# A change to a kernel

A Trainium2 kernel in raw Bass. Each change is traced through the code before it is run; then its result is given, and at the end why.

## The inputs

From the reference program:

~~~python
kernel_name = 'mk_early_fusion_d2_tok_img1024_r4_4190af'
~~~

The reference program's inputs, by name, type and shape:

~~~text
x: float32 [16, 3, 96, 96]
txt: float32 [16, 77, 256]
L0_tok_W: float32 [768, 256]
L0_tok_b: float32 [256]
L0_tok_cls_token: float32 [1, 1, 256]
L0_attn_Wqkv: float32 [256, 768]
L0_attn_bqkv: float32 [768]
L0_attn_Wproj: float32 [256, 256]
L0_attn_bproj: float32 [256]
L0_ffn_W1: float32 [8, 256, 1024]
L0_ffn_b1: float32 [8, 1024]
L0_ffn_W2: float32 [8, 1024, 256]
L0_ffn_b2: float32 [8, 256]
L0_ffn_Wr: float32 [256, 8]
L0_ffn_br: float32 [8]
L1_attn_qkv_w: float32 [256, 256]
L1_attn_temp: float32 [16, 1]
L1_attn_out_w: float32 [256, 256]
L1_attn_out_b: float32 [256]
L1_ffn_weight: float32 [256, 256]
L1_ffn_bias: float32 [256]
L1_ffn_so_conv_w: float32 [64, 4]
L1_ffn_so_conv_b: float32 [64]
L1_ffn_so_gamma: float32 [64]
L1_ffn_so_beta: float32 [64]
L1_ffn_so_lin_w: float32 [256, 64]
L1_ffn_so_lin_b: float32 [256]
L1_ffn_si_conv_w: float32 [64, 4]
L1_ffn_si_conv_b: float32 [64]
L1_ffn_si_gamma: float32 [64]
L1_ffn_si_beta: float32 [64]
L1_ffn_si_lin_w: float32 [256, 64]
L1_ffn_si_lin_b: float32 [256]
~~~

## The kernel

This version passes the check below. Parts that the changes do not touch are left out, as marked.

~~~python
from contextlib import ExitStack
import concourse.bass as bass
from concourse import mybir
F32 = mybir.dt.float32
BF16 = mybir.dt.bfloat16
ALU = mybir.AluOpType
ACT = mybir.ActivationFunctionType
AX = mybir.AxisListType
B = 16
T = 114
NP = 36
C = 256
KT = C // 128
PK = 768 // 128
GB = 4
G = B // GB
GT = GB * T
NH, HD = 16, 16
HQ = 4
NQ = NH // HQ
# ... lines 21 to 35 left out
def early_fusion(nc: bass.Bass, patches, h_base, tok_w, wkv, wq, bkv, bq, wproj, bproj, mask4, ident,
                 w1, b1, w2, b2, wr, br, route_consts, tssa_w, temp, head_of, head_to, out_w, out_b,
                 conv_col, conv_mask, conv_b, gamma, beta, lin_w, lin_b, ffn_w, ffn_bias, out):
    with ExitStack() as ctx:
        def sb(name, shape, dt=F32):
            return ctx.enter_context(nc.sbuf_tensor(name, shape, dt))
        def sem(name):
            return ctx.enter_context(nc.semaphore(name))
        bank = [ctx.enter_context(nc.psum_tensor(f"bank{i}", [128, 512], F32)) for i in range(8)]
        x_rows = nc.dram_tensor("x_rows", (B * T + 128, ROW), F32, kind="Internal").ap()
        h_rows = nc.dram_tensor("h_rows", (B * T + 128, C), F32, kind="Internal").ap()
        H = sb("h", [T, B, C])
        ID = sb("identity", [128, 128])
        EP = sb("eps", [128, 1])
        ONE = sb("ones_row", [1, 128])
        XN = sb("x_normed", [T, GB, C])
        XT = sb("x_normed_T", [128, KT, GT])
        ST = sb("ln_stats", [T, B, 6])
        MV = sb("ln_mean_var", [T, B, 2])
        SD = sb("ln_std", [T, B])
        RS = sb("ln_rstd", [T, B])
        h_loaded = sem("h_loaded")
        consts_loaded = sem("consts_loaded")
        const_set = sem("const_set")
        waited = sem("waited")
        def finish_norm(stage):
            stats_made, std_made, aggregated = (sem(f"{stage}_{n}") for n in ("stats", "std", "aggr"))
            def on_vector(dve):
                for b in range(B):
                    ins = dve.bn_aggr(MV[:, b, :], ST[:, b, :])
                ins.then_inc(aggregated, 1)
                dve.wait_ge(std_made, 1)
                dve.reciprocal(RS[:, :], SD[:, :]).then_inc(stats_made, 1)
                dve.wait_ge(stats_made, 1)
            def on_scalar(act):
                act.wait_ge(aggregated, 1)
                act.activation(SD[:, :], MV[:, :, 1], ACT.Sqrt, bias=EP[0:T, :]).then_inc(std_made, 1)
            return on_vector, on_scalar
        with ExitStack() as p1:
            PT = p1.enter_context(nc.sbuf_tensor("patches_T", [128, GB // 2, PK, 128], F32))
            TW = p1.enter_context(nc.sbuf_tensor("tok_w", [128, PK, C], F32))
            patches_loaded, tok_w_loaded = sem("patches_loaded"), sem("tok_w_loaded")
            tok_in_psum, tok_added = sem("tok_in_psum"), sem("tok_added")
            with nc.Block() as block:
                @block.sync
                def _(sp):
                    sp.dma_start(TW[:], tok_w).then_inc(tok_w_loaded, 16)
                    sp.dma_start(H[:], h_base).then_inc(h_loaded, 16)
                    sp.dma_start(ID[:], ident).then_inc(consts_loaded, 16)
                    sp.dma_start(PT[:], patches[0]).then_inc(patches_loaded, 16)
                    with sp.Fori(1, G) as g:
                        sp.wait_ge(tok_in_psum, g * 2)
                        sp.dma_start(PT[:], patches[bass.ds(g, 1)].rearrange("a p q k m -> (a p) q k m")).then_inc(patches_loaded, 16)
                @block.tensor
                def _(pe):
                    pe.wait_ge(tok_w_loaded, 16)
                    with pe.Fori(0, G) as g:
                        pe.wait_ge(patches_loaded, g * 16 + 16)
                        for q in range(2):
                            pe.wait_ge(tok_added, g * GB + 2 * q + 1)
                            for k in range(PK):
                                mm = pe.matmul(bank[q][:, 0:C], PT[:, q, k, :], TW[:, k, :], start=k == 0, stop=k == PK - 1)
                            mm.then_inc(tok_in_psum, 1)
                @block.vector
                def _(dve):
# ... lines 101 to 103 left out
                    with dve.Fori(0, G) as g:
                        for q in range(2):
                            dve.wait_ge(tok_in_psum, g * 2 + q + 1)
                            for j in range(2):
                                b = g * GB + 2 * q + j
                                rows = H[0:NP + 1, bass.ds(b, 1), :].rearrange("p a c -> p (a c)")
                                dve.tensor_tensor(rows, bank[q][64 * j:64 * j + NP + 1, 0:C], rows, ALU.add).then_inc(tok_added, 1)
                        dve.wait_ge(tok_added, g * GB + GB + 3)
                        for j in range(GB):
                            b = g * GB + j
                            dve.bn_stats(ST[:, bass.ds(b, 1), :].rearrange("p a c -> p (a c)"),
                                         H[:, bass.ds(b, 1), :].rearrange("p a c -> p (a c)")).then_inc(const_set, 1)
                    dve.wait_ge(const_set, B)
        def after(eng, signal, value):
            eng.wait_ge(signal, value)
            eng.sem_inc(waited, 1)
        def normalise(dve, g, xn_ready):
            for j in range(GB):
                b = g * GB + j
                dve.tensor_scalar(XN[:, j, :], H[:, bass.ds(b, 1), :].rearrange("p a c -> p (a c)"),
                                  MV[:, bass.ds(b, 1), 0], RS[:, bass.ds(b, 1)],
                                  ALU.subtract, ALU.mult).then_inc(xn_ready, 1)
        def row(t, b):
            return t[:, bass.ds(b, 1), :].rearrange("p a c -> p (a c)")
        with ExitStack() as p2:
            def psb(name, shape, dt=F32):
                return p2.enter_context(nc.sbuf_tensor(name, shape, dt))
            WKV = psb("wkv", [128, KT, NH * 32])
            WQ = psb("wq", [128, KT, NH * 32])
            BKV = psb("bkv", [128, NH])
            BQ = psb("bq", [128, NH])
            WP = psb("wproj", [128, KT, C])
            BP = psb("bproj", [T, C])
# ... lines 137 to 145 stand in the diff
            YT = psb("y_T", [128, 2, GT])
# ... lines 147 to 180 stand in the diff
                    def move_probs(g, q, b):
                        n = 4 * q + b
# ... lines 183 to 223 stand in the diff
                        s = bank[b][0:T, 0:GT].rearrange("p (h s) -> p h s", h=HQ)
                        dve.tensor_reduce(MX[:, b, :], s, AX.X, ALU.max).then_inc(max_made, 1)
                        if q >= 2:
                            dve.wait_ge(pT_in_psum, g * 16 + 4 * (q - 2) + b + 1)
                        dve.wait_ge(max_made, n)
                        dve.tensor_tensor(PR[:, q % 2, b, :].rearrange("p (h s) -> p h s", h=HQ), s,
                                          MX[:, b, :].rearrange("p (h a) -> p h a", a=1).to_broadcast([T, HQ, T]),
                                          ALU.subtract).then_inc(s_shifted, 1)
                    def norm_y(g, q):
# ... lines 233 to 277 stand in the diff
                            for b in range(GB):
                                mm = pe.matmul(bank[b][0:T, h * T:h * T + T], Q[32 * b:32 * b + HD, r:r + T],
# ... lines 280 to 358 stand in the diff
            XG = psb("moe_rows", [T, B, ROW])
            KEEPB = psb("kept_bf", [T, E, B], BF16)
            W1 = psb("w1", [128, 2, KT, HID])
            W2 = psb("w2", [128, 2, HT, C])
            B1 = psb("b1", [128, 2, HT])
            RC = psb("route_consts", [128, RCOLS])
            IDX = psb("token_of_slot", [128, E, NBLK], I32)
            TB = psb("expert_counts", [1, 3 * E], I32)
            iota1, thr, pidx, pad, negpad, bidx, reset, tri = (RC[:, a:b] for a, b in zip(RAT[:-1], RAT[1:]))
            wld = [sem(f"experts_loaded{i}") for i in range(2)]
            def load_expert(sp, e, s):
                for dst, src in ((W1[:, s], w1), (W2[:, s], w2), (B1[:, s], b1)):
                    src = src[e] if isinstance(e, int) else src[bass.ds(e, 1)]
                    if not isinstance(e, int):
                        src = src.rearrange("a p k n -> (a p) k n") if len(src.shape) == 4 else src.rearrange("a p k -> (a p) k")
                    sp.dma_start(dst, src).then_inc(wld[s], 16)
            with ExitStack() as p3a:
                def psb(name, shape, dt=F32):
                    return p3a.enter_context(nc.sbuf_tensor(name, shape, dt))
                WR = psb("wr", [128, KT, E])
                BR = psb("br", [E, 1])
                B2 = psb("b2", [E, C])
                LT = psb("logits_T", [E, GT])
                LG = psb("logits", [T, GB, E])
                M8 = psb("logits_sorted", [T, GB, E])
                KEEP = psb("kept", [T, GB, E])
                EX = psb("gate_exp", [T, GB, E])
                SM = psb("gate_sum", [T, GB])
                GT8 = psb("gates", [T, GB, E])
                GTT = psb("gates_T", [E, GT])
                ZR = psb("zero_rows", [128, ROW])
                ld = sem("router_loaded")
                xn_ready, xnT_in_psum, xnT_ready = sem("m_xn"), sem("m_xnT_psum"), sem("m_xnT")
                lT_in_psum, lT_ready, l_in_psum = sem("lT_psum"), sem("lT"), sem("l_psum")
                gate, gate_exp, gT_in_psum, gT_ready = sem("gate"), sem("gate_exp_made"), sem("gT_psum"), sem("gT")
                bias_in_psum, bias_added = sem("b2_psum"), sem("b2_added")
                x_copied, zeros_set, rows_stored = sem("x_copied"), sem("zeros_set"), sem("rows_stored")
                on_vector, on_scalar = finish_norm("ln2")
                with nc.Block() as block:
                    @block.sync
                    def _(sp):
                        for dst, src in ((WR, wr), (BR, br), (B2, b2), (RC, route_consts)):
                            sp.dma_start(dst[:], src).then_inc(ld, 16)
# ... lines 402 to 406 left out
                        with sp.Fori(0, G) as g:
                            four = bass.ds(g * GB, GB)
# ... lines 409 to 411 left out
                            sp.wait_ge(bias_added, g * GB + 2 * GB)
                            sp.dma_start(h_rows[0:B * T, :].rearrange("(b t) c -> t b c", t=T)[:, four, :], H[:, four, :]).then_inc(rows_stored, 16)
                        sp.wait_ge(rows_stored, 16 * (2 + 2 * G))
                    @block.gpsimd
                    def _(pool):
                        pool.memset(ZR[:], 0.0).then_inc(zeros_set, 1)
                        with pool.Fori(0, G) as g:
                            after(pool, xn_ready, g * GB + GB)
                            pool.tensor_copy(XG[:, bass.ds(g * GB, GB), 0:C], XN[:]).then_inc(x_copied, 1)
                    @block.scalar
                    def _(act):
                        on_scalar(act)
                        act.wait_ge(ld, 64)
                        with act.Fori(0, G) as g:
                            for k in range(KT):
                                act.wait_ge(xnT_in_psum, g * KT + k + 1)
                                act.activation(XT[:, k, :], bank[4 + k][:, 0:GT], ACT.Copy).then_inc(xnT_ready, 1)
                            act.wait_ge(lT_in_psum, g + 1)
                            act.activation(LT[:], bank[0][0:E, 0:GT], ACT.Identity, bias=BR[:]).then_inc(lT_ready, 1)
# ... lines 431 to 433 left out
                            act.activation(GTT[:], bank[2][0:E, 0:GT], ACT.Copy).then_inc(gT_ready, 1)
                    @block.vector
                    def _(dve):
                        on_vector(dve)
                        dve.sem_inc(bias_added, GB)
                        with dve.Fori(0, G) as g:
                            four = bass.ds(g * GB, GB)
                            normalise(dve, g, xn_ready)
                            dve.wait_ge(l_in_psum, g + 1)
                            dve.tensor_copy(LG[:], bank[1][0:T, 0:GB * E].rearrange("p (b e) -> p b e", e=E)).then_inc(gate, 1)
                            after(dve, gate, g * 7 + 1)
# ... lines 445 to 448 left out
                            second = M8[:, :, 1:2].to_broadcast([T, GB, E])
                            dve.tensor_tensor(KEEPB[:, :, four].rearrange("p e b -> p b e"), LG[:], second, ALU.is_ge)
                            dve.tensor_tensor(KEEP[:], LG[:], second, ALU.is_ge)
                            dve.tensor_tensor(EX[:], LG[:], M8[:, :, 0:1].to_broadcast([T, GB, E]), ALU.subtract).then_inc(gate, 1)
                            dve.wait_ge(gate_exp, g + 1)
                            dve.tensor_tensor(EX[:], EX[:], KEEP[:], ALU.mult).then_inc(gate, 1)
                            dve.wait_ge(gate, g * 7 + 4)
                            dve.tensor_reduce(SM[:], EX[:], AX.X, ALU.add).then_inc(gate, 1)
# ... lines 457 to 459 left out
                            inv = SM[:].rearrange("p (b a) -> p b a", a=1).to_broadcast([T, GB, E])
                            dve.tensor_tensor(XG[:, four, C:C + E], EX[:], inv, ALU.mult)
                            dve.tensor_tensor(GT8[:], EX[:], inv, ALU.mult).then_inc(gate, 1)
                            for j in range(GB):
                                b = g * GB + j
                                dve.wait_ge(bias_in_psum, g * GB + j + 1)
                                dve.tensor_tensor(row(H, b), bank[3 + 4 * (j % 2)][0:T, 0:C], row(H, b), ALU.add).then_inc(bias_added, 1)
                            dve.wait_ge(x_copied, g + 1)
                        dve.wait_ge(gate, 7 * G)
                        dve.wait_ge(bias_added, B + GB)
                    @block.tensor
                    def _(pe):
                        pe.wait_ge(ld, 64)
                        with pe.Fori(0, G) as g:
                            pe.wait_ge(xn_ready, g * GB + GB)
                            for k in range(KT):
                                for b in range(GB):
                                    mm = pe.transpose(bank[4 + k][:, b * T:b * T + T], XN[:, b, k * 128:k * 128 + 128], ID[0:T, 0:T])
                                mm.then_inc(xnT_in_psum, 1)
                            pe.wait_ge(xnT_ready, g * KT + KT)
                            for k in range(KT):
                                mm = pe.matmul(bank[0][0:E, 0:GT], WR[:, k, :], XT[:, k, :], start=k == 0, stop=k == KT - 1)
                            mm.then_inc(lT_in_psum, 1)
                            after(pe, lT_ready, g + 1)
                            for b in range(GB):
                                mm = pe.transpose(bank[1][0:T, b * E:b * E + E], LT[:, b * T:b * T + T], ID[0:E, 0:E])
                            mm.then_inc(l_in_psum, 1)
                            pe.wait_ge(gate, g * 7 + 7)
                            for b in range(GB):
                                mm = pe.transpose(bank[2][0:E, b * T:b * T + T], GT8[:, b, :], ID[0:T, 0:T])
                            mm.then_inc(gT_in_psum, 1)
                            pe.wait_ge(gT_ready, g + 1)
                            for b in range(GB):
                                pe.wait_ge(bias_added, g * GB + b + GB - 1)
                                pe.matmul(bank[3 + 4 * (b % 2)][0:T, 0:C], GTT[:, b * T:b * T + T], B2[:, :], start=True, stop=True).then_inc(bias_in_psum, 1)
            with ExitStack() as p3b:
                def psb(name, shape, dt=F32):
                    return p3b.enter_context(nc.sbuf_tensor(name, shape, dt))
                TRI = psb("before", [T, T], BF16)
# ... lines 499 to 513 left out
                with nc.Block() as block:
                    @block.tensor
                    def _(pe):
# ... lines 517 to 527 left out
                    def _(dve):
# ... lines 529 to 533 left out
                        def last(t, k):
                            return t.rearrange("p (n a) -> p n a", a=1).to_broadcast([t.shape[0], t.shape[1], k])
# ... lines 536 to 567 left out
            with ExitStack() as p3c:
                def psb(name, shape, dt=F32):
                    return p3c.enter_context(nc.sbuf_tensor(name, shape, dt))
# ... lines 571 to 581 left out
                h_back = [sem(f"h_back{g}") for g in range(G)]
# ... lines 583 to 593 left out
                with nc.Block() as block:
                    @block.sync
                    def _(sp):
# ... lines 597 to 604 left out
                        for g in range(G):
                            sp.dma_start(H[:, g * GB:g * GB + GB, :], h_rows[g * GT:g * GT + GT, :].rearrange("(b t) c -> t b c", t=T)).then_inc(h_back[g], 16)
                    @block.gpsimd
                    def _(pool):
                        def gather(made):
                            after(pool, idx_copied, made)
                            pool.indirect_dma_start(GX[:], None, x_rows, bass.IndirectOffsetOnAxis(ap=IG[:], axis=0)).then_inc(gathered, 16)
                        def add_rows(n, made):
                            after(pool, idx_copied, made)
                            after(pool, y_scaled, n + 1)
                            pool.indirect_dma_start(h_rows, bass.IndirectOffsetOnAxis(ap=IS[:], axis=0), YW[:], None, compute_op=ALU.add).then_inc(scattered, 16)
# ... lines 616 to 620 left out
                        def body(u, e, s, p):
                            pool.wait_ge(gathered, u * 16 + 16)
                            pool.wait_ge(xT_in_psum, u + 1)
                            after(pool, weight_copied, u + 1)
                            pool.tensor_copy(IG[:], IF[:, bass.ds(u + 1, 1)]).then_inc(idx_copied, 1)
                            gather(u * 2 + 3)
                            after(pool, scattered, u * 16 + 16)
                            pool.tensor_copy(IS[:], IF[:, bass.ds(u, 1)]).then_inc(idx_copied, 1)
                            add_rows(u + 1, u * 2 + 4)
                        blocks(pool, body)
                    @block.scalar
                    def _(act):
# ... lines 633 to 637 left out
                        def body(u, e, s, p):
                            act.wait_ge(wld[s], p * 48 + 48)
                            for i in range(HT):
                                act.wait_ge(hid_in_psum, u * HT + i + 1)
                                at = 128 * (i // 4)
                                act.activation(HB[:, i, :], bank[i % 4][:, at:at + 128], ACT.Gelu, bias=B1[:, s, i:i + 1]).then_inc(hid_ready, 1)
                            move_xT(u + 1)
                        blocks(act, body)
                    @block.vector
                    def _(dve):
# ... lines 648 to 659 left out
                        def body(u, e, s, p):
# ... lines 661 to 676 left out
                    def _(pe):
# ... lines 678 to 684 left out
                        def body(u, e, s, p):
# ... lines 686 to 701 left out
        with ExitStack() as p4:
            def psb(name, shape, dt=F32):
                return p4.enter_context(nc.sbuf_tensor(name, shape, dt))
# ... lines 705 to 728 left out
            xn_ready, xnT_in_psum, xnT_ready = sem("t_xn"), sem("t_xnT_psum"), sem("t_xnT")
            w_in_psum, w_ready, chain, norms_made = sem("w_psum"), sem("w_ready"), sem("tssa_chain"), sem("norms_made")
            s_in_psum, s_shifted, pi_exp, pi_made = sem("ts_psum"), sem("ts_shifted"), sem("pi_exp"), sem("pi_made")
            piT_in_psum, piT_ready, pie_in_psum, pie_ready, piw_made = sem("piT_psum"), sem("piT"), sem("pie_psum"), sem("pie"), sem("piw")
            oT_made, o_in_psum, h_added, bias_added, st_made = sem("oT"), sem("to_psum"), sem("t_h_added"), sem("t_bias"), sem("t_stats_made")
            on_vector, on_scalar = finish_norm("ln3")
            def four(t, g):
                return t[:, :, g * GB:g * GB + GB, :]
            with nc.Block() as block:
                @block.sync
                def _(sp):
                    for dst, src in ((AW, tssa_w), (OW, out_w), (OB, out_b), (TM, temp), (HO, head_of), (HTO, head_to)):
                        sp.dma_start(dst[:], src).then_inc(ld, 16)
                @block.gpsimd
                def _(pool):
                    pool.wait_ge(ld, 96)
                    for g in range(G):
                        pool.wait_ge(xn_ready, g * GB + GB)
                        hs = H[:, g * GB:g * GB + GB, :]
                        pool.tensor_tensor(hs, hs, OB[:].rearrange("p (a c) -> p a c", a=1).to_broadcast([T, GB, C]), ALU.add).then_inc(bias_added, 1)
                    for g in range(G):
                        pool.wait_ge(pie_ready, g + 1)
                        pool.tensor_tensor(four(PIW, g), four(PIE, g), four(WT, g), ALU.mult).then_inc(piw_made, 1)
                @block.scalar
                def _(act):
                    on_scalar(act)
                    def project(g):
                        for k in range(KT):
                            act.wait_ge(w_in_psum, g * KT + k + 1)
                            w = bank[2 * (g % 2) + k][:, 0:GT].rearrange("p (b t) -> p b t", t=T)
                            act.activation(four(WSQ, g)[:, k], w, ACT.Square)
                            ins = act.activation(four(WT, g)[:, k], w, ACT.Copy)
                        ins.then_inc(w_ready, 1)
# ... lines 762 to 796 left out
                def _(dve):
# ... lines 798 to 855 left out
                    def add_to_h(g):
                        dve.wait_ge(bias_added, g + 1)
                        for b in range(g * GB, g * GB + GB):
                            dve.wait_ge(o_in_psum, b + 1)
                            dve.tensor_tensor(H[:, b, :], bank[4 + b % 4][0:T, 0:C], H[:, b, :], ALU.add).then_inc(h_added, 1)
                        for b in range(g * GB, g * GB + GB):
                            dve.wait_ge(h_added, b + 1)
                            dve.bn_stats(ST[:, b, :], H[:, b, :]).then_inc(st_made, 1)
# ... lines 864 to 886 left out
                def _(pe):
                    pe.wait_ge(ld, 96)
                    def project(g):
# ... lines 890 to 903 left out
                    def scores(h):
                        pe.wait_ge(norms_made, h + 1)
                        for b in range(h * HB_, h * HB_ + HB_):
                            j = b - h * HB_
                            for k in range(KT):
                                mm = pe.matmul(bank[6 + h][0:T, j * NH:j * NH + NH], WSQ[:, k, b, :], RI[:, k, b, :], start=k == 0, stop=k == KT - 1)
                        mm.then_inc(s_in_psum, 1)
# ... lines 911 to 948 left out
        with ExitStack() as p5:
            def psb(name, shape, dt=F32):
                return p5.enter_context(nc.sbuf_tensor(name, shape, dt))
# ... lines 952 to 965 left out
            CST = psb("bn_stats", [128, G, 6])
# ... lines 967 to 969 left out
            xn_ready, xnT_in_psum, xnT_ready = sem("f_xn"), sem("f_xnT_psum"), sem("f_xnT")
# ... lines 971 to 973 left out
            on_vector, on_scalar = finish_norm("ln4")
            with nc.Block() as block:
                @block.sync
                def _(sp):
                    for dst, src in ((CC, conv_col), (CM, conv_mask), (CB, conv_b), (GA, gamma), (BE, beta), (LW, lin_w), (LB, lin_b), (FW, ffn_w), (FB, ffn_bias)):
                        sp.dma_start(dst[:], src).then_inc(ld, 16)
                @block.gpsimd
                def _(pool):
# ... lines 982 to 985 left out
                    with pool.Fori(0, G) as g:
                        after(pool, xn_ready, g * GB + GB)
                        pool.tensor_copy(X4[:, bass.ds(g * GB, GB), :], XN[:]).then_inc(x_kept, 1)
                        hs = H[:, bass.ds(g * GB, GB), :]
# ... lines 990 to 992 left out
                def _(act):
# ... lines 994 to 1010 left out
                def _(dve):
# ... lines 1012 to 1029 left out
                def _(pe):
# ... lines 1031 to 1050 left out
            EE = psb("score_exp", [T, 2, 2, C])
            E8 = psb("top8_exp", [T, 2, 2, 8])
            REM = psb("score_rest", [T, 2, 2, C])
# ... lines 1054 to 1060 left out
            xab, l_in_psum, m8, ee, top, picked, xs_ready, os_ready, xsT_in_psum, xsT, in_psum, oo = (
# ... lines 1062 to 1096 left out
                    def exp_scores(b, s):
                        if not (isinstance(b, int) and b < 2):
                            act.wait_ge(picked, b - 1)
                        act.wait_ge(m8, b * 2 + 2)
                        for r in range(2):
                            act.activation(EE[:, s, r, :], bank[2 * s + r][0:T, 0:C], ACT.Exp, bias=NM[:, s, r:r + 1],
                                           accum_out=SS[:, s, r:r + 1])
                            ins = act.activation(E8[:, s, r, :], M8[:, s, r, :], ACT.Exp, bias=NM[:, s, r:r + 1])
                        ins.then_inc(ee, 1)
# ... lines 1106 to 1150 left out
                def _(sp):
                    for s in range(2):
                        sp.sem_inc(stored[s], 16)
                    with sp.Fori(0, B // 2) as i:
                        for s in range(2):
                            sp.wait_ge(oo, made(i * 2 + s))
                            sp.dma_start(out[bass.ds(i * 2 + s, 1)].rearrange("b t c -> t (b c)"), OO[:, s, :]).then_inc(stored[s], 16)
                    for s in range(2):
                        sp.wait_ge(stored[s], 16 * (B // 2) + 16)
# ... lines 1160 to 1206 left out
    o["bkv"] = np.tile(np.concatenate([bb[1], bb[2]], -1).T, (GB, 1))
    o["bq"] = np.tile(np.concatenate([bb[0], np.zeros_like(bb[0])], -1).T, (GB, 1))
# ... lines 1209 to 1212 left out
    o["mask4"] = np.tile(m, (1, HQ)).astype(f)
# ... lines 1214 to 1235 left out
    both = lambda n: np.concatenate([a[f"L1_ffn_so_{n}"], a[f"L1_ffn_si_{n}"]]).reshape(-1, 1)
# ... lines 1237 to 1253 left out
~~~

## The check

Each version is built for the chip and then run in the instruction-level simulator with its race detector on. The run must end, and the outputs must be finite and agree with the reference within bounds. A version can fail by a data race, a semaphore race, a deadlock, NaN or inf, wrong values, a read of memory that it has not written, or a refusal by the build. The simulator fills memory that was never written with NaN and refuses most reads of bytes that still belong to an earlier tile. The race detector takes semaphore waits and drains, with what follows from them, as order. Queue order serves between TensorE's matmuls and transposes, except in the row-tile case below; on another engine it does not order a compute instruction's write after an earlier compute instruction's read, whatever the distance. It also counts as data races, when nothing orders them, two engines on one PSUM bank and 32-partition quadrant, reads included; two matmuls from different row tiles of one tiling mode into one bank and quadrant; and two Pool instructions in which different Q7 cores both read or both write the same 16 partitions, the cores being counted from each operand's start partition. A wait on an engine's compute instruction covers its earlier compute instructions. Most reads of SBUF or PSUM bytes last written under another tensor's name are refused, padding included.

## Change 1, to the kernel above

~~~diff
--- before.py
+++ after.py
@@ -137,9 +137,92 @@
             MF = psb("mask4_f", [T, GT])
             MK = psb("mask4", [T, GT], BF16)
             IB = psb("identity_bf", [128, 128], BF16)
+            KVA = psb("kv_T_all", [128, G, T * NH])
+            QA = psb("q_T_all", [128, G, T * NH])
+            VS = psb("v_rows", [T, NH, GB, 32])
+            attn_w_loaded = sem("attn_w_loaded")
+            v_frame_set, mask_made = sem("v_frame_set"), sem("mask_made")
+            xn_ready, xnT_in_psum, xnT_ready = sem("a_xn"), sem("a_xnT_psum"), sem("a_xnT")
+            kv_in_psum, q_in_psum, kv_made, q_made = sem("kv_psum"), sem("q_psum"), sem("kv_made"), sem("q_made")
+            bias_added = sem("bproj_added")
+            on_vector, on_scalar = finish_norm("ln1")
+            n_loads = 7
+            with ExitStack() as p2a:
+                XN2 = p2a.enter_context(nc.sbuf_tensor("attn_x", [T, 2, GB, C], F32))
+                XTA = p2a.enter_context(nc.sbuf_tensor("attn_x_T", [128, KT, GB, G, T], F32))
+                with nc.Block() as block:
+                    @block.sync
+                    def _(sp):
+                        for dst, src in ((WKV, wkv), (WQ, wq), (BKV, bkv), (BQ, bq), (WP, wproj), (BP, bproj), (MF, mask4)):
+                            sp.dma_start(dst[:], src).then_inc(attn_w_loaded, 16)
+                    @block.gpsimd
+                    def _(pool):
+                        pool.memset(VS[:, :, :, HD:32], 0.0).then_inc(v_frame_set, 1)
+                        pool.wait_ge(v_frame_set, 1)
+                        pool.memset(VS[:, :, :, HD:HD + 1], 1.0).then_inc(v_frame_set, 1)
+                        pool.wait_ge(attn_w_loaded, 16 * n_loads)
+                        for g in range(G):
+                            pool.wait_ge(xn_ready, g * GB + GB)
+                            hs = H[:, g * GB:g * GB + GB, :]
+                            pool.tensor_tensor(hs, hs, BP[:].rearrange("p (a c) -> p a c", a=1).to_broadcast([T, GB, C]), ALU.add).then_inc(bias_added, 1)
+                        pool.wait_ge(bias_added, G)
+                        pool.wait_ge(v_frame_set, 2)
+                    @block.scalar
+                    def _(act):
+                        on_scalar(act)
+                        for g in range(G):
+                            for k in range(KT):
+                                act.wait_ge(xnT_in_psum, g * KT + k + 1)
+                                act.activation(XTA[:, k, :, g, :], bank[4 + 2 * (g % 2) + k][:, 0:GT].rearrange("p (b t) -> p b t", t=T), ACT.Copy).then_inc(xnT_ready, 1)
+                        act.wait_ge(attn_w_loaded, 16 * n_loads)
+                        for c in range(NH):
+                            act.wait_ge(kv_in_psum, c + 1)
+                            act.activation(KVA[:].rearrange("p g (t c) -> p g t c", c=NH)[:, :, :, c], bank[c % 2][:, 0:GT].rearrange("p (g t) -> p g t", t=T),
+                                           ACT.Identity, bias=BKV[:, c:c + 1]).then_inc(kv_made, 1)
+                        act.wait_ge(kv_made, NH)
+                    @block.vector
+                    def _(dve):
+                        on_vector(dve)
+                        for g in range(G):
+                            if g >= 2:
+                                dve.wait_ge(xnT_in_psum, (g - 1) * KT)
+                            for j in range(GB):
+                                b = g * GB + j
+                                dve.tensor_scalar(XN2[:, g % 2, j, :], H[:, b, :], MV[:, b, 0:1], RS[:, b:b + 1], ALU.subtract, ALU.mult).then_inc(xn_ready, 1)
+                        dve.wait_ge(attn_w_loaded, 16 * n_loads)
+                        dve.wait_ge(consts_loaded, 16)
+                        dve.tensor_copy(IB[:], ID[:])
+                        dve.tensor_copy(MK[:], MF[:]).then_inc(mask_made, 1)
+                        for c in range(NH):
+                            dve.wait_ge(q_in_psum, c + 1)
+                            dve.tensor_scalar(QA[:].rearrange("p g (t c) -> p g t c", c=NH)[:, :, :, c], bank[2 + c % 2][:, 0:GT].rearrange("p (g t) -> p g t", t=T),
+                                              BQ[:, c:c + 1], None, ALU.add).then_inc(q_made, 1)
+                        dve.wait_ge(q_made, NH)
+                        dve.wait_ge(mask_made, 1)
+                    @block.tensor
+                    def _(pe):
+                        pe.wait_ge(consts_loaded, 16)
+                        for g in range(G):
+                            pe.wait_ge(xn_ready, g * GB + GB)
+                            if g >= 2:
+                                pe.wait_ge(xnT_ready, (g - 1) * KT)
+                            for k in range(KT):
+                                for b in range(GB):
+                                    mm = pe.transpose(bank[4 + 2 * (g % 2) + k][:, b * T:b * T + T], XN2[:, g % 2, b, k * 128:k * 128 + 128], ID[0:T, 0:T])
+                                mm.then_inc(xnT_in_psum, 1)
+                        pe.wait_ge(attn_w_loaded, 16 * n_loads)
+                        pe.wait_ge(xnT_ready, G * KT)
+                        for c in range(NH):
+                            for w, first, in_psum, emptied in ((WKV, 0, kv_in_psum, kv_made), (WQ, 2, q_in_psum, q_made)):
+                                if c >= 2:
+                                    pe.wait_ge(emptied, c - 1)
+                                for k in range(KT):
+                                    for j in range(GB):
+                                        mm = pe.matmul(bank[first + c % 2][32 * j:32 * j + 32, 0:GT], w[:, k, c * 32:c * 32 + 32],
+                                                       XTA[:, k, j].rearrange("p g t -> p (g t)"), start=k == 0, stop=k == KT - 1)
+                                mm.then_inc(in_psum, 1)
             KV = psb("kv_T", [128, T * NH])
             Q = psb("q_T", [128, T * NH])
-            VS = psb("v_rows", [T, NH, GB, 32])
             PR = psb("probs", [T, 2, GB, GT])
             PTR = psb("probs_T", [T, 2, GB, GT])
             MX = psb("row_max", [T, GB, HQ])
@@ -147,34 +230,27 @@
             RD = psb("row_sum_recip", [T, HQ, GB])
             YN = psb("y_normed", [T, GB, C])
             YNT = psb("y_normed_T", [128, KT, GT])
-            attn_w_loaded = sem("attn_w_loaded")
-            v_frame_set, mask_made = sem("v_frame_set"), sem("mask_made")
-            xn_ready, xnT_in_psum, xnT_ready = sem("a_xn"), sem("a_xnT_psum"), sem("a_xnT")
-            qkv_in_psum, qkv_ready = sem("qkv_psum"), sem("qkv")
+            q_copied, kv_copied = sem("q_copied"), sem("kv_copied")
             vT_in_psum, v_ready = sem("vT_psum"), sem("v_ready")
             s_in_psum, s_shifted, max_made, p_ready = sem("s_psum"), sem("s_shifted"), sem("max_made"), sem("p_ready")
             pT_in_psum, pT_ready = sem("pT_psum"), sem("pT")
             y_in_psum, yT_ready, yrow_in_psum, y_normed, rd_made = (sem(n) for n in ("y_psum", "yT", "yrow_psum", "y_normed", "rd_made"))
-            ynT_in_psum, ynT_ready, proj_in_psum, h_added, bias_added = (sem(n) for n in ("ynT_psum", "ynT", "proj_psum", "h_added", "bproj_added"))
-            st_made = sem("a_stats_made")
-            on_vector, on_scalar = finish_norm("ln1")
-            n_loads = 7
+            ynT_in_psum, ynT_ready, proj_in_psum, h_added, st_made = (sem(n) for n in ("ynT_psum", "ynT", "proj_psum", "h_added", "a_stats_made"))
+            def groups(eng, body):
+                body(0, False)
+                with eng.Fori(1, G) as g:
+                    body(g, True)
             with nc.Block() as block:
-                @block.sync
-                def _(sp):
-                    for dst, src in ((WKV, wkv), (WQ, wq), (BKV, bkv), (BQ, bq), (WP, wproj), (BP, bproj), (MF, mask4)):
-                        sp.dma_start(dst[:], src).then_inc(attn_w_loaded, 16)
                 @block.gpsimd
                 def _(pool):
-                    pool.wait_ge(attn_w_loaded, 16 * n_loads)
-                    with pool.Fori(0, G) as g:
-                        pool.wait_ge(xn_ready, g * GB + GB)
-                        hs = H[:, bass.ds(g * GB, GB), :]
-                        pool.tensor_tensor(hs, hs, BP[:].rearrange("p (a c) -> p a c", a=1).to_broadcast([T, GB, C]), ALU.add).then_inc(bias_added, 1)
+                    def body(g, late):
+                        if late:
+                            after(pool, s_in_psum, g * 16)
+                        pool.tensor_copy(Q[:], QA[:, bass.ds(g, 1), :].rearrange("p a n -> p (a n)")).then_inc(q_copied, 1)
+                        pool.tensor_copy(KV[:], KVA[:, bass.ds(g, 1), :].rearrange("p a n -> p (a n)")).then_inc(kv_copied, 1)
+                    groups(pool, body)
                 @block.scalar
                 def _(act):
-                    on_scalar(act)
-                    act.wait_ge(v_frame_set, 1)
                     def exp_scores(g, q, b):
                         act.wait_ge(s_shifted, g * 16 + 4 * q + b + 1)
                         act.activation(PR[:, q % 2, b, :], PR[:, q % 2, b, :], ACT.Exp, scale=HD ** -0.5).then_inc(p_ready, 1)
@@ -183,41 +259,32 @@
                         act.wait_ge(pT_in_psum, g * 16 + n + 1)
                         act.activation(PTR[:, q % 2, b, :], bank[4 + n % 2][0:T, 0:GT], ACT.Copy).then_inc(pT_ready, 1)
                     def move_y(g, q):
-                        act.wait_ge(y_in_psum, g * 4 + q + 1)
+                        act.wait_ge(y_in_psum, g * NQ + q + 1)
                         act.activation(YT[:, q % 2, :], bank[6][:, 0:GT], ACT.Copy).then_inc(yT_ready, 1)
-                    with act.Fori(0, G) as g:
-                        for k in range(KT):
-                            act.wait_ge(xnT_in_psum, g * KT + k + 1)
-                            act.activation(XT[:, k, :], bank[4 + k][:, 0:GT], ACT.Copy).then_inc(xnT_ready, 1)
+                    def move_normed(g):
+                        for k in range(KT):
+                            act.wait_ge(ynT_in_psum, g * KT + k + 1)
+                            act.activation(YNT[:, k, :], bank[6 + k][:, 0:GT], ACT.Copy).then_inc(ynT_ready, 1)
+                    def body(g, late):
+                        for b in range(GB):
+                            exp_scores(g, 0, b)
                         for q in range(NQ):
                             act.wait_ge(vT_in_psum, g * NQ + q + 1)
                             act.activation(VS[:, HQ * q:HQ * q + HQ, :, 0:HD],
                                            bank[4 + q % 2][0:T, :].rearrange("p (h b d) -> p h b d", h=HQ, b=GB)[:, :, :, HD:2 * HD],
                                            ACT.Copy).then_inc(v_ready, 1)
-                        for b in range(GB):
-                            exp_scores(g, 0, b)
+                        if late:
+                            move_normed(g - 1)
                         for q in range(NQ):
                             for b in range(GB):
                                 move_probs(g, q, b)
                                 if q + 1 < NQ:
                                     exp_scores(g, q + 1, b)
                             move_y(g, q)
-                        for k in range(KT):
-                            act.wait_ge(ynT_in_psum, g * KT + k + 1)
-                            act.activation(YNT[:, k, :], bank[4 + k][:, 0:GT], ACT.Copy).then_inc(ynT_ready, 1)
+                    groups(act, body)
+                    move_normed(G - 1)
                 @block.vector
                 def _(dve):
-                    on_vector(dve)
-                    dve.memset(VS[:, :, :, HD:32], 0.0).then_inc(rd_made, 1)
-                    dve.wait_ge(rd_made, 1)
-                    dve.memset(VS[:, :, :, HD:HD + 1], 1.0).then_inc(v_frame_set, 1)
-                    dve.sem_inc(yT_ready, 1)
-                    dve.sem_inc(y_normed, 1)
-                    dve.sem_inc(h_added, GB)
-                    dve.wait_ge(attn_w_loaded, 16 * n_loads)
-                    dve.wait_ge(consts_loaded, 16)
-                    dve.tensor_copy(IB[:], ID[:])
-                    dve.tensor_copy(MK[:], MF[:]).then_inc(mask_made, 1)
                     def shift_scores(g, q, b):
                         n = g * 16 + 4 * q + b + 1
                         dve.wait_ge(s_in_psum, n)
@@ -233,45 +300,40 @@
                         dve.wait_ge(yrow_in_psum, g * NQ + q + 1)
                         y = bank[7][0:T, :].rearrange("p (h b d) -> p h b d", h=HQ, b=GB)
                         dve.reciprocal(RD[:], y[:, :, :, HD]).then_inc(rd_made, 1)
-                        dve.wait_ge(rd_made, g * NQ + q + 2)
+                        dve.wait_ge(rd_made, g * NQ + q + 1)
                         dve.tensor_tensor(YN[:].rearrange("p b (h d) -> p h b d", d=HD)[:, HQ * q:HQ * q + HQ],
                                           y[:, :, :, 0:HD],
                                           RD[:].rearrange("p h (b a) -> p h b a", a=1).to_broadcast([T, HQ, GB, HD]),
                                           ALU.mult).then_inc(y_normed, 1)
-                    with dve.Fori(0, G) as g:
-                        normalise(dve, g, xn_ready)
-                        for n in range(8):
-                            dve.wait_ge(qkv_in_psum, g * 8 + n + 1)
-                            dst, bias = (KV, BKV) if n < 4 else (Q, BQ)
-                            c0 = 4 * (n % 4)
-                            dve.tensor_tensor(dst[:].rearrange("p (t c) -> p c t", c=NH)[:, c0:c0 + 4, :],
-                                              bank[n % 4][:, 0:GT].rearrange("p (c t) -> p c t", c=4),
-                                              bias[:, c0:c0 + 4].rearrange("p (c a) -> p c a", a=1).to_broadcast([128, 4, T]),
-                                              ALU.add).then_inc(qkv_ready, 1)
+                    def add_to_h(g):
+                        for j in range(GB):
+                            b = g * GB + j
+                            dve.wait_ge(proj_in_psum, g * GB + j + 1)
+                            dve.tensor_tensor(row(H, b), bank[6 + j // 2][0:T, (j % 2) * C:(j % 2) * C + C], row(H, b), ALU.add).then_inc(h_added, 1)
+                            dve.wait_ge(h_added, g * GB + j + 1)
+                            dve.bn_stats(row(ST, b), row(H, b)).then_inc(st_made, 1)
+                    def body(g, late):
                         for q in range(NQ):
-                            if q == NQ - 1:
+                            if q == 3:
                                 norm_y(g, 0)
                             for b in range(GB):
                                 shift_scores(g, q, b)
-                        for q in range(1, NQ):
-                            norm_y(g, q)
-                        dve.wait_ge(bias_added, g + 1)
-                        for j in range(GB):
-                            b = g * GB + j
-                            dve.wait_ge(proj_in_psum, g * GB + j + 1)
-                            dve.tensor_tensor(row(H, b), bank[j][0:T, 0:C], row(H, b), ALU.add).then_inc(h_added, 1)
-                            dve.wait_ge(h_added, g * GB + j + 1 + GB)
-                            dve.bn_stats(row(ST, b), row(H, b)).then_inc(st_made, 1)
+                            if late and q == 0:
+                                norm_y(g - 1, NQ - 1)
+                            if late and q == 1:
+                                add_to_h(g - 1)
+                        norm_y(g, 1)
+                        norm_y(g, 2)
+                    groups(dve, body)
+                    norm_y(G - 1, NQ - 1)
+                    add_to_h(G - 1)
                     dve.wait_ge(st_made, B)
                 @block.tensor
                 def _(pe):
-                    pe.wait_ge(consts_loaded, 16)
-                    pe.wait_ge(attn_w_loaded, 16 * n_loads)
-                    pe.wait_ge(mask_made, 1)
                     def scores(g, q):
                         for b in range(GB):
-                            if q:
-                                pe.wait_ge(s_shifted, g * 16 + 4 * (q - 1) + b + 1)
+                            if q or not isinstance(g, int):
+                                pe.wait_ge(s_shifted, g * 16 + 4 * q - 3 + b)
                             pe.matmul(bank[b][0:T, 0:GT], IB[0:T, 0:T], MK[:, :], start=True, stop=False, skip_group_check=True)
                         for h in range(HQ):
                             r = (HQ * q + h) * T
@@ -280,79 +342,84 @@
                                                KV[32 * b:32 * b + HD, r:r + T], start=False, stop=True, skip_group_check=True)
                                 if h == HQ - 1:
                                     mm.then_inc(s_in_psum, 1)
+                    def transpose_v(g, late):
+                        for q in range(NQ):
+                            if q >= 2:
+                                pe.wait_ge(v_ready, g * NQ + q - 1)
+                            elif late:
+                                pe.wait_ge(pT_ready, g * 16)
+                            for h in range(HQ):
+                                r = (HQ * q + h) * T
+                                mm = pe.transpose(bank[4 + q % 2][0:T, h * 128:h * 128 + 128], KV[:, r:r + T], ID[:, :])
+                            mm.then_inc(vT_in_psum, 1)
                     def transpose_probs(g, q):
                         for b in range(GB):
                             n = 4 * q + b
                             if n >= 2:
                                 pe.wait_ge(pT_ready, g * 16 + n - 1)
+                            else:
+                                pe.wait_ge(v_ready, g * NQ + NQ)
                             pe.wait_ge(p_ready, g * 16 + n + 1)
                             for h in range(HQ):
                                 mm = pe.transpose(bank[4 + n % 2][0:T, h * T:h * T + T], PR[:, q % 2, b, h * T:h * T + T], ID[0:T, 0:T])
                             mm.then_inc(pT_in_psum, 1)
-                    def apply_probs(g, q):
+                    def apply_probs(g, q, late):
                         pe.wait_ge(pT_ready, g * 16 + 4 * q + 4)
-                        pe.wait_ge(yT_ready, g * NQ + q + 1)
+                        if q:
+                            pe.wait_ge(yT_ready, g * NQ + q)
+                        elif late:
+                            pe.wait_ge(h_added, g * GB)
                         for h in range(HQ):
                             for b in range(GB):
                                 mm = pe.matmul(bank[6][32 * b:32 * b + 32, h * T:h * T + T], VS[:, HQ * q + h, b, :],
                                                PTR[:, q % 2, b, h * T:h * T + T], start=True, stop=True)
                         mm.then_inc(y_in_psum, 1)
                     def y_rows(g, q):
-                        pe.wait_ge(yT_ready, g * NQ + q + 2)
-                        pe.wait_ge(y_normed, g * NQ + q + 1)
+                        pe.wait_ge(yT_ready, g * NQ + q + 1)
+                        if q:
+                            pe.wait_ge(y_normed, g * NQ + q)
                         for h in range(HQ):
                             mm = pe.transpose(bank[7][0:T, h * 128:h * 128 + 128], YT[:, q % 2, h * T:h * T + T], ID[:, :])
                         mm.then_inc(yrow_in_psum, 1)
-                    with pe.Fori(0, G) as g:
-                        pe.wait_ge(xn_ready, g * GB + GB)
+                    def transpose_y(g):
+                        pe.wait_ge(y_normed, g * NQ + NQ)
                         for k in range(KT):
                             for b in range(GB):
-                                mm = pe.transpose(bank[4 + k][:, b * T:b * T + T], XN[:, b, k * 128:k * 128 + 128], ID[0:T, 0:T])
-                            mm.then_inc(xnT_in_psum, 1)
-                        pe.wait_ge(xnT_ready, g * KT + KT)
-                        pe.wait_ge(h_added, g * GB + GB)
-                        for n in range(8):
-                            if n >= 4:
-                                pe.wait_ge(qkv_ready, g * 8 + n - 3)
-                            w = WKV if n < 4 else WQ
-                            for c in range(4):
-                                col = (4 * (n % 4) + c) * 32
-                                for k in range(KT):
-                                    for b in range(GB):
-                                        mm = pe.matmul(bank[n % 4][32 * b:32 * b + 32, c * T:c * T + T], w[:, k, col:col + 32],
-                                                       XT[:, k, b * T:b * T + T], start=k == 0, stop=k == KT - 1)
-                            mm.then_inc(qkv_in_psum, 1)
-                        for q in range(NQ):
-                            pe.wait_ge(qkv_ready, g * 8 + 4)
-                            if q >= 2:
-                                pe.wait_ge(v_ready, g * NQ + q - 1)
-                            for h in range(HQ):
-                                r = (HQ * q + h) * T
-                                mm = pe.transpose(bank[4 + q % 2][0:T, h * 128:h * 128 + 128], KV[:, r:r + T], ID[:, :])
-                            mm.then_inc(vT_in_psum, 1)
-                        pe.wait_ge(qkv_ready, g * 8 + 8)
-                        scores(g, 0)
-                        pe.wait_ge(v_ready, g * NQ + NQ)
-                        for q in range(NQ):
-                            if q + 1 < NQ:
-                                scores(g, q + 1)
-                            transpose_probs(g, q)
-                            if q:
-                                y_rows(g, q - 1)
-                            apply_probs(g, q)
-                        y_rows(g, NQ - 1)
-                        pe.wait_ge(y_normed, g * NQ + NQ + 1)
-                        pe.wait_ge(pT_ready, g * 16 + 16)
-                        for k in range(KT):
-                            for b in range(GB):
-                                mm = pe.transpose(bank[4 + k][:, b * T:b * T + T], YN[:, b, k * 128:k * 128 + 128], ID[0:T, 0:T])
+                                mm = pe.transpose(bank[6 + k][:, b * T:b * T + T], YN[:, b, k * 128:k * 128 + 128], ID[0:T, 0:T])
                             mm.then_inc(ynT_in_psum, 1)
+                    def project(g):
                         pe.wait_ge(ynT_ready, g * KT + KT)
-                        pe.wait_ge(s_shifted, g * 16 + 16)
                         for b in range(GB):
                             for k in range(KT):
-                                mm = pe.matmul(bank[b][0:T, 0:C], YNT[:, k, b * T:b * T + T], WP[:, k, :], start=k == 0, stop=k == KT - 1)
+                                mm = pe.matmul(bank[6 + b // 2][0:T, (b % 2) * C:(b % 2) * C + C], YNT[:, k, b * T:b * T + T], WP[:, k, :], start=k == 0, stop=k == KT - 1)
                             mm.then_inc(proj_in_psum, 1)
+                    def body(g, late):
+                        pe.wait_ge(q_copied, g + 1)
+                        pe.wait_ge(kv_copied, g + 1)
+                        scores(g, 0)
+                        transpose_v(g, late)
+                        if late:
+                            y_rows(g - 1, NQ - 1)
+                        scores(g, 1)
+                        if late:
+                            transpose_y(g - 1)
+                        transpose_probs(g, 0)
+                        if late:
+                            project(g - 1)
+                        scores(g, 2)
+                        apply_probs(g, 0, late)
+                        transpose_probs(g, 1)
+                        y_rows(g, 0)
+                        apply_probs(g, 1, late)
+                        scores(g, 3)
+                        for q in range(2, NQ):
+                            transpose_probs(g, q)
+                            y_rows(g, q - 1)
+                            apply_probs(g, q, late)
+                    groups(pe, body)
+                    y_rows(G - 1, NQ - 1)
+                    transpose_y(G - 1)
+                    project(G - 1)
         with ExitStack() as p3:
             def psb(name, shape, dt=F32):
                 return p3.enter_context(nc.sbuf_tensor(name, shape, dt))
~~~

### Trace

**Step 1. Inventory, in diff order.**
- Hunk 1: adds KVA, QA; moves VS, semaphores, ln1 and loads up. A new block p2a with XN2 and XTA does all normalising (XN2 slot g%2), transposes (banks 4..7), K/V (banks 0,1) and Q (banks 2,3). Pool sets the VS frame and adds BP to H.
- Hunk 2: adds q_copied and kv_copied; drops the qkv semaphores. `groups` peels g=0, then loops 1..3. Pool copies QA/KVA slices into Q/KV.
- ACT hunk: the order is exp(0), v rows, `move_normed(g-1)`, probs. YNT now comes from banks 6,7.
- DVE hunk: the pre-increments go. `norm_y(g-1,3)` and `add_to_h(g-1)` move into the next group. The projection is read from `bank[6 + j // 2]`, columns `(j % 2) * C`.
- PE hunks: score wait becomes `g * 16 + 4 * q - 3 + b`; new `transpose_v`, `transpose_y`, `project` into banks 6,7; new body order.

**Step 2. Space and names.** KVA and QA are 4·1824·4 = 29184 B each, VS 8192, XN2 8192, XTA 14592. With H (16384), weights and PR/PTR (14592 each), the partition stays far below 208 KiB. KV and Q take bytes freed by p2a, and Pool copies fill them whole before PE waits for `q_copied` and `kv_copied`. No stale name is read there.

**Step 3. p2a normalise and transpose.** At g=2 DVE rewrites XN2 slot 0 after `xnT_in_psum` ≥ 2, which is group 0's two sets of transposes. At g=3 it waits for 4. PE at g=2 rewrites banks 4,5 after `xnT_ready` ≥ 2, and at g=3 banks 6,7 after 4. Pool changes H of group g only after `xn_ready` ≥ 4g+4. All three hand-overs are ordered.

**Step 4. p2a projections.** Is the index map right? XTA[:, k, j] is (g t), output partitions 32j..32j+31, 456 columns. ACT stores column c at t*NH+c within g, the layout that the removed `"p (t c) -> p c t"` gave. Do the four interleaved accumulations clear each other? They are in four different quadrants, and the Trainium skill's PSUM page measures `first_mm` as clearing only the bank's written quadrants, so no. Reuse: c=2 waits for `kv_made` ≥ 1 and `q_made` ≥ 1; c=15 waits for 14. These are the previous users of the same banks.

**Step 5. p2a tail.** ACT waits for kv_made 16, DVE for q_made 16 and mask_made 1 (IB is an earlier DVE instruction), Pool for bias_added 4 and v_frame_set 2. The ones memset overlaps the zero memset but waits for it. The removed `bias_added` wait in DVE is thus replaced by Pool's wait before the block ends.

**Step 6. Pool copies.** For g=1 Pool waits for `s_in_psum` ≥ 16, the last score matmul of group 0. PE issued group 0's `transpose_v` earlier, so both readers of KV are covered. g=3 waits for 48, likewise.

**Step 7. Scores and PR.** g=0, q=0 has no wait; banks 0..3 were emptied in p2a. g=1, q=0, b=0 waits for 13, which is shift (0,3,0); g=3 waits for 45, likewise. Can shift(1,0,b) overwrite PR slot 0 before group 0's last transposes read it? DVE waits for `s_in_psum` 17+b, which comes after those transposes on PE. That matmul's completion covers them.

**Step 8. Banks 4,5 and VS.** `transpose_v` at g=1 waits for `pT_ready` ≥ 16; q=2,3 wait for v_ready 5 and 6; `transpose_probs` for n<2 waits for v_ready 8. ACT overwrites VS after `vT_in_psum`, later on PE than `apply_probs(0,3)`. Covered.

**Step 9. Banks 6,7 up to the projection, g=1.** `y_rows(0,3)` waits for yT_ready 4 (bank 6 read) and y_normed 3 (bank 7 read). `transpose_y(0)` waits for y_normed 4. `project(0)` waits for `ynT_ready` ≥ 2, so ACT has read both banks. After it, `apply_probs(1,0)` waits for h_added ≥ 4 before touching bank 6. The entrance and exit of this stretch are guarded.

**Step 10. Inside the projection.** What lies between b=0 and b=1? PE runs
`mm = pe.matmul(bank[6 + b // 2][0:T, (b % 2) * C:(b % 2) * C + C], ...)` and `mm.then_inc(proj_in_psum, 1)` for each b, with no wait within the b loop. DVE runs `dve.wait_ge(proj_in_psum, g * GB + j + 1)` and then reads `bank[6 + j // 2]`.
For g=0:
- b=0 writes bank 6, columns 0..255; proj_in_psum becomes 1.
- DVE j=0 is released at 1 and reads bank 6, columns 0..255, partitions 0..113.
- PE b=1 writes bank 6, columns 256..511, partitions 0..113, and needs no signal from DVE.

The read of j=0 and the two matmuls of b=1 are in the same bank and quadrants. DVE's wait orders it only after b=0, and PE's next wait on `h_added` is in `apply_probs`, after all four b. Could disjoint columns save it? The Trainium skill's PSUM page says that a collision is per bank × quadrant whatever the address, and reports the error for disjoint columns too. The check counts this pair as a race. b=2 and b=3 repeat it in bank 7.
The replaced code put each b in its own bank (`bank[b]`, `bank[j]`), so this pair did not exist.

**Step 11. Is accumulation also harmed?** b=1's start clears bits of bank 6 after b=0's k=1 matmul has issued, and MATMULs complete in order. b=0's group is already closed, so its values stand.

**Step 12. Deadlock on the new order.** In body(1) DVE does shift(0), then needs `y_rows(0,3)`. PE reaches it after `transpose_v`, which needs ACT's v copies, which need exp(0) ahead of them on ACT and PE's own earlier transposes. DVE then does shift(1) and waits for `project(0)`, which needs `move_normed(0)` on ACT, and that follows the v copies. `norm_y(1,0)` before shift(3) needs `y_rows(1,0)`, issued before `scores(1,3)`. `apply_probs(1,1)` needs exp(2) on ACT, given by shift(2), which DVE did earlier. No cycle. The epilogue runs y_rows, transpose_y, project in matching order on all three engines.

**Step 13. Weighing.** Layout, reuse and counts hold everywhere else traced. The unordered pair in `project`/`add_to_h` exists on every schedule, first for group 0's projection inside trip g=1, and again in each later group. Since the order is missing rather than merely tight, the race detector should report it whatever the timing. Values would otherwise be correct. The forecast is a data race by PSUM bank conflict between PE and DVE in bank 6.

Verdict before the run: it fails with a data race (chance of passing: 4 in 100).

### Result

The version failed with a data race.

~~~text
PsumBankConflict: PSUM bank conflict (core 0): DVE READ(bank6) and the earlier PE WRITE(bank6) both use PSUM bank 6, partitions 0-31, and nothing orders them: the earlier instruction is PE instruction #660 and engine DVE is only synchronized with PE instructions through #658.
Prior Instruction I-1737 :  PE Matmult out=[dt.float32@bank6_set+256:[[512, 114], [1, 256]]] in=[dt.float32@wproj_set+256:[[512, 128], [1, 256]], dt.float32@y_normed_T_set+570:[[912, 128], [1, 114]]] start_tensor_calc=False stop_tensor_calc=True tile_size=(128, 128) tile_position=(0, 0)  update:S[proj_psum]++1
Current Instruction I-1117 : DVE TensorTensor out=[dt.float32@h_set:R[DVE_tmp_1122][[4096, 114], [1, 256]]] in=[dt.float32@bank6_set:[[512, 114], [1, 256]], dt.float32@h_set:R[DVE_tmp_1122][[4096, 114], [1, 256]]] op=AluOpType.add  update:S[h_added]++1
~~~

## Trying a fix

Step 10 found this: the PE write with proj_psum++ at bank6+256 (#660) is b=1's last matmul, while DVE's read of bank6, j=0, is ordered only through #658, b=0's. Each bank's first read must wait for both its projections, in bank 7 too.

~~~diff
--- before.py
+++ after.py
@@ -309,5 +309,5 @@
                         for j in range(GB):
                             b = g * GB + j
-                            dve.wait_ge(proj_in_psum, g * GB + j + 1)
+                            dve.wait_ge(proj_in_psum, g * GB + 2 * (j // 2) + 2)
                             dve.tensor_tensor(row(H, b), bank[6 + j // 2][0:T, (j % 2) * C:(j % 2) * C + C], row(H, b), ALU.add).then_inc(h_added, 1)
                             dve.wait_ge(h_added, g * GB + j + 1)
~~~

The waits become 2, 2, 4, 4 past g * GB, so every read of bank 6 or 7 follows both matmul groups in that bank. PE waits for nothing from DVE inside `project`, so no cycle arises. The `h_added` wait in `apply_probs` still guards reuse of both banks. Later increments of `proj_in_psum` follow the counted ones on PE. The remaining risk is a second fault in the reordered pipeline or in lines left out. Chance of passing: 92 in 100.

The patched version passed the check.

The pass confirms that the waits of 2, 2, 4 and 4 order DVE's projection adds after both writers of their bank, with no second fault shown; the patched version was not run on a chip. It cures the fault and gives up only the unsafe overlap of j=0 with b=1, and likewise in bank 7. The forecast's "every read of bank 6 or 7" holds only for the adds in `add_to_h`: `norm_y` also reads bank 7.

## Why change 1 failed

The rule is the check's: two engines on one PSUM bank and quadrant with nothing ordering them are a race. Before the change, `bank[b]` and `bank[j]` gave each output its own bank, so a signal per output was enough.

The order is missing on a chip too, so the two accesses can overlap there. The Trainium skill's PSUM page measures TensorE-write against VectorE-read on one bank and quadrant raising `PSUM_COLLISION`, disjoint columns included, with colliding reads mostly returning wrong data. This kernel was not run on a chip.

The trace in hindsight. The forecast was right, and step 10 decided it: it named the bank, the engines and the pair of accesses in the message. The recount agrees on the `xnT_in_psum` waits of 2 and 4, the `v_ready` waits of 5, 6 and 8, and `h_added` ≥ 4. The patched version settles for the checker the doubts closed in steps 2 to 9 and 12 (space, stale names, the p2a hand-overs, the Pool copies, the shared banks, the new order): it keeps the lines they rest on and changes only DVE's wait for `proj_in_psum`. Step 11's claim that the values stand concerns only the accumulation bits; a colliding read is a separate matter, covered by step 10.

To carry over. When a change packs two matmul outputs into one PSUM bank, check for each read by another engine that every write to that bank and quadrant is ordered before it or after it. A per-output signal orders the read only after its own output and the earlier ones of that engine, so alone it suffices against a later output only while that output is in another bank or quadrant.
